# A change to a kernel

A Trainium2 kernel in raw Bass. Each change is traced through the code before it is run; then its result is given, and at the end why.

## The inputs

From the reference program:

~~~python
kernel_name = 'mk_decoder_preln_d1_seqx_r4_f0cea7'
~~~

The reference program's inputs, by name, type and shape:

~~~text
x: float32 [4, 1024, 256]
ctx_768: float32 [4, 77, 192]
L0_attn_W_in: float32 [1088, 256]
L0_attn_dw_weight: float32 [512, 4]
L0_attn_dw_bias: float32 [512]
L0_attn_W_bc: float32 [4096, 512]
L0_attn_W_out: float32 [256, 512]
L0_attn_skip: float32 [512]
L0_attn_A_log: float32 [32, 32]
L0_attn_dt_bias: float32 [32]
L0_xattn_wq: float32 [256, 256]
L0_xattn_bq: float32 [256]
L0_xattn_wk: float32 [192, 256]
L0_xattn_bk: float32 [256]
L0_xattn_wv: float32 [192, 256]
L0_xattn_bv: float32 [256]
L0_xattn_wo: float32 [256, 256]
L0_xattn_bo: float32 [256]
L0_ffn_sW1: float32 [1, 256, 1024]
L0_ffn_sb1: float32 [1, 1024]
L0_ffn_sW2: float32 [1, 1024, 256]
L0_ffn_sb2: float32 [1, 256]
L0_ffn_rW1: float32 [15, 256, 512]
L0_ffn_rb1: float32 [15, 512]
L0_ffn_rW2: float32 [15, 512, 256]
L0_ffn_rb2: float32 [15, 256]
L0_ffn_gW: float32 [256, 15]
L0_ffn_gb: float32 [15]
~~~

## The kernel

This version passes the check below. Parts that the changes do not touch are left out, as marked.

~~~python
from contextlib import ExitStack
import numpy as np
import concourse.bass as bass
from concourse import mybir
F32 = mybir.dt.float32
I32 = mybir.dt.int32
ALU = mybir.AluOpType
ACT = mybir.ActivationFunctionType
AX = mybir.AxisListType
P = 128
B, T, DM = 4, 1024, 256
NTOK = B * T
DI, H, N, DH = 512, 32, 32, 16
KCONV = 4
L = 64
CH = 4
UT = CH * L
NU = NTOK // UT
TT = UT // P
NT = NTOK // P
UPB = T // UT
G, J = 8, 4
LANES = G * CH
EPS_LN, EPS_BC = 1e-5, 1e-8
DT_MIN, DT_MAX, Y_MAX = 1e-4, 0.1, 0.106
class Signal:
    def __init__(self, sem, per):
        self.sem, self.per = sem, per
    def wait(self, eng, u, k):
        eng.wait_ge(self.sem, k if u is None else u * self.per + k)
def constants():
    c = {}
    c["ident"] = np.eye(P, dtype=np.float32)
    jn = np.arange(P) // N
    hn = jn[:, None] * G + np.arange(G)[None]
    c["sel"] = (hn[:, :, None] == np.arange(H)[None, None]).astype(np.float32)
    c["causal"] = (np.arange(L)[None] >= (np.arange(P) % L)[:, None]).astype(np.float32)
    r = np.ones((P, UT), np.float32)
    r[:, ::L] = 0
    c["resetm"] = r
    par = (np.arange(P) // 16) % 2
    c["parity"] = np.stack([par == 0, par == 1], 1).astype(np.float32)
    c["pick"] = np.tile(((np.arange(P) % 32)[:, None, None] == np.arange(4)[None, :, None]).astype(np.float32),
                        (1, 1, SK))
    c["onesz"] = np.tile((np.arange(32)[None] // DQ == np.arange(2)[:, None]).astype(np.float32)[None], (SK, 1, 1))
    c["allones"] = np.ones((P, P), np.float32)
    c["before"] = (np.arange(P)[:, None] < np.arange(P)[None]).astype(np.float32)
    c["thr"] = np.tile(np.arange(NTOK // RT, dtype=np.float32)[None] * RT, (P, 1))
    c["tids"] = np.arange(NRT + 2, dtype=np.float32)[None]
    c["padid"] = (NTOK + (np.arange(P)[:, None] * ZR + np.arange(ZR)[None]) % RT).astype(np.int32)
    c["tokid"] = (np.arange(NT)[None] * P + np.arange(P)[:, None]).astype(np.int32)
    return c
PT = 512
NPASS = NTOK // PT
PA = PT // P
PBANKS = 5
PAD = (KCONV - 1) * B
assert PA == B
def projection_order():
    order = [("xT", 0, k) for k in range(2)]
    for u in range(NPASS):
        order += [("val", u, m) for m in range(4)] + [("par", u, 0)]
        if u > 0:
            order += [("vt", u - 1, b) for b in range(B)]
        if u + 1 < NPASS:
            order += [("xT", u + 1, k) for k in range(2)]
        order += [("gate", u, m) for m in range(4)]
    return order + [("vt", NPASS - 1, b) for b in range(B)]
PRING = projection_order()
PIDX = {k: i for i, k in enumerate(PRING)}
def projections(nc, d, x, st, wbc):
    with ExitStack() as ctx:
        def sb(name, shape, dt=F32):
            return ctx.enter_context(nc.sbuf_tensor("p_" + name, shape, dt))
        def ps(name, shape):
            return ctx.enter_context(nc.psum_tensor("pp_" + name, shape, F32))
        def sem(name):
            return ctx.enter_context(nc.semaphore("p_" + name))
        ident = sb("ident", [P, P])
        win = sb("win", [P, 2, 2 * DI + 2 * H])
        convw = sb("convw", [P, 4, KCONV])
        convb = sb("convb", [P, 4])
# ... lines 83 to 92 left out
        valt = sb("valt", [P, 2, 4, PT])
        vtok = sb("vtok", [P, 2, B, 2, DI])
        sg = sb("sg", [P, 2, 4, PT])
        rawp = sb("rawp", [2 * H, PT])
        ring = ps("ring", [P, PBANKS, 512])
        w_loaded = sem("w_loaded")
        NW = 4
# ... lines 100 to 117 left out
        valt_out = [sem(f"valt_out{i}") for i in range(2)]
        step = sem("step")
        block = ctx.enter_context(nc.Block())
        @block.sync
# ... lines 122 to 131 left out
            def store_raw(u):
                sp.wait_ge(raw_ready, u + 1)
                for q in range(2):
                    sp.dma_start(st["raw"][q, u // 2, :, (u % 2) * PT:(u % 2 + 1) * PT],
                                 rawp[q * H:(q + 1) * H, :]).then_inc(raw_out, 16)
            def store_sg(u):
                sp.wait_ge(sg_ready, 4 * u + 4)
                for v in range(2):
                    sp.dma_start(st["sg"][2 * u + v], sg[:, u % 2, :, v * UT:(v + 1) * UT]).then_inc(sg_out[u % 2], 16)
            def store_valt(u):
                sp.wait_ge(valt_ready, 4 * u + 4)
                for v in range(2):
                    sp.dma_start(st["valt"][2 * u + v], valt[:, u % 2, :, v * UT:(v + 1) * UT]) \
                        .then_inc(valt_out[u % 2], 16)
            def store_vtok(u):
                sp.wait_ge(vtok_ready, 2 * B * (u + 1))
                for v in range(2):
                    for q in range(2):
                        sp.dma_start(st["vtok"][2 * u + v, q], vtok[v * L:(v + 1) * L, u % 2, :, q, :]) \
                            .then_inc(vtok_out[u % 2], 16)
# ... lines 152 to 182 left out
            def normed_turned(u):
                pe.wait_ge(xn_ready, u + 1)
                for k in range(2):
                    o = put(("xT", u, k))
                    for a in range(PA):
                        mm = pe.transpose(o[:, a * P:(a + 1) * P], xn[:, u % 2, a, k * P:(k + 1) * P], ident[:])
                    mm.then_inc(ring_full, 1)
# ... lines 190 to 202 left out
            def gates(u):
                for m in range(4):
                    o = put(("gate", u, m))
                    for k in range(2):
                        mm = pe.matmul(o, win[:, k, m * P:(m + 1) * P], xnt[:, u % 2, k, :],
                                       start=(k == 0), stop=(k == 1))
                    mm.then_inc(ring_full, 1)
            def values_turned(u):
                pe.wait_ge(valt_ready, 4 * u + 4)
                for b in range(B):
                    o = put(("vt", u, b))
                    for k in range(4):
                        mm = pe.transpose(o[:, k * P:(k + 1) * P],
                                          valt[:, u % 2, k, :].rearrange("p (t b) -> p t b", b=B)[:, :, b], ident[:])
                    mm.then_inc(ring_full, 1)
# ... lines 218 to 227 left out
        def _(act):
            act.wait_ge(init_ready, 1)
            act.wait_ge(stats_ready, 1)
            nc.scalar.activation(std[:, 0], mv[:, 0, :, 1], ACT.Sqrt, bias=epsln[:, 0:1]).then_inc(std_ready, 1)
            def take(key):
                n = PIDX[key]
                act.wait_ge(ring_full, n + 1)
                return ring[:, n % PBANKS, :]
            def normed_turned(u):
                for k in range(2):
                    o = take(("xT", u, k))
                    nc.scalar.copy(xnt[:, u % 2, k, :].rearrange("p (t b) -> p b t", b=B),
                                   o.rearrange("p (b t) -> p b t", b=B)).then_inc(xnt_ready, 1)
            def values(u):
                if u >= 2:
                    act.wait_ge(conv_ready, 4 * (u - 1) + 4)
                for m in range(4):
                    o = take(("val", u, m))
                    nc.scalar.copy(vraw[:, u % 2, m, PAD:], o).then_inc(vraw_ready, 1)
                o = take(("par", u, 0))
                if u > 0:
                    act.wait_ge(raw_out, 32 * u)
                nc.scalar.copy(rawp[:], o[0:2 * H, :]).then_inc(raw_ready, 1)
            def gates(u):
                if u >= 2:
                    act.wait_ge(sg_out[u % 2], 32 * (u // 2))
                for m in range(4):
                    o = take(("gate", u, m))
                    nc.scalar.activation(sg[:, u % 2, m, :], o, ACT.Silu).then_inc(sg_ready, 1)
            def convolved(u):
                if u >= 2:
                    act.wait_ge(valt_out[u % 2], 32 * (u // 2))
                for m in range(4):
                    act.wait_ge(conv_ready, 4 * u + m + 1)
                    nc.scalar.activation(valt[:, u % 2, m, :], cv[:, m, :], ACT.Silu).then_inc(valt_ready, 1)
            def values_turned(u):
                if u >= 2:
                    act.wait_ge(vtok_out[u % 2], 64 * (u // 2))
                for b in range(B):
                    o = take(("vt", u, b)).rearrange("p (x q e) -> p x q e", q=2, e=DH)
                    for q in range(2):
                        nc.scalar.copy(vtok[:, u % 2, b, q, :].rearrange("p (x q e) -> p x q e", q=2, e=DH)[:, :, q, :],
                                       o[:, :, q, :]).then_inc(vtok_ready, 1)
            normed_turned(0)
            for u in range(NPASS):
                values(u)
                if u == 0:
                    act.wait_ge(stats_ready, 2)
                    nc.scalar.activation(std[:, 1:].rearrange("p u a -> p (u a)"),
                                         mv[:, 1:, :, 1].rearrange("p u a -> p (u a)"), ACT.Sqrt,
                                         bias=epsln[:, 0:1]).then_inc(std_ready, 1)
                else:
                    values_turned(u - 1)
                if u + 1 < NPASS:
# ... lines 282 to 286 left out
        def _(dve):
            V = nc.vector
# ... lines 289 to 293 left out
            def link(ins):
                chain[0] += 1
                ins.then_inc(step, 1)
                dve.wait_ge(step, chain[0])
            def statistics(u0, u1, k):
                for u in range(u0, u1):
                    for a in range(PA):
                        ins = V.bn_stats(bst[:, u, a, :], xt[:, u, a, :])
                link(ins)
                for u in range(u0, u1):
                    for a in range(PA):
                        ins = V.bn_aggr(mv[:, u, a, :], bst[:, u, a, :])
                ins.then_inc(stats_ready, 1)
                dve.wait_ge(std_ready, k)
                link(V.reciprocal(rstd[:, u0:u1], std[:, u0:u1]))
            def normed(u):
                if u >= 2:
                    dve.wait_ge(xnt_ready, 2 * (u - 1))
                for a in range(PA):
                    ins = V.tensor_scalar(xn[:, u % 2, a, :], xt[:, u, a, :], mv[:, u, a, 0:1], rstd[:, u, a:a + 1],
                                          ALU.subtract, ALU.mult)
                ins.then_inc(xn_ready, 1)
            def convolution(u):
                for k in range(4):
# ... lines 318 to 323 left out
                    for q in range(3):
                        ins = V.scalar_tensor_tensor(cv[:, k, :], vraw[:, u % 2, k, q * B:q * B + PT],
                                                     convw[:, k, q:q + 1], cv[:, k, :], ALU.mult, ALU.add)
                        if q == 2:
                            ins.then_inc(conv_ready, 1)
                        else:
                            link(ins)
            dve.wait_ge(x_first, 16)
# ... lines 332 to 340 left out
GP = G // 2
UQ = NU // B
def mixer(nc, d, st, wbc, x, x1):
    with ExitStack() as ctx:
        def sb(name, shape, dt=F32):
            return ctx.enter_context(nc.sbuf_tensor(name, shape, dt))
        def ps(name, shape):
            return ctx.enter_context(nc.psum_tensor(name, shape, F32))
        def sem(name):
            return ctx.enter_context(nc.semaphore(name))
        ident = sb("ident", [P, P])
        sel = sb("sel", [P, G, H])
        causal = sb("causal", [P, L])
        resetm = sb("resetm", [P, UT])
        wout = sb("wout", [P, 4, DM])
        amat = sb("amat", [P, G])
        nega = sb("nega", [P, G])
        skip = sb("skip", [P, 4])
        one = sb("one", [P, 1])
        epsb = sb("epsb", [P, 1])
        phi = sb("phi", [P, L + 1, 2, 2, LANES])
        dtb = sb("dtb", [P, 1])
        coef = sb("coef", [P, 2, G, UT])
        uu = sb("uu", [P, 2, 2, LANES])
        pinv = sb("pinv", [P, G, UT])
        iqe = sb("iqe", [P, LANES])
        pend = sb("pend", [P, 2, LANES])
        em = sb("em", [P, 2, 2, LANES])
        valt = sb("valt", [P, 2, 4, UT])
        dub = sb("dub", [P, B, DI])
        sg = sb("sg", [P, 4, UT])
        xs = sb("xs", [P, 2, DM])
        bc = sb("bc", [P, GP, 4, 2, UT])
        sq = sb("sq", [P, 2, 2, UT])
        nr = sb("nr", [P, UT])
        pq = sb("pq", [P, 2, UT])
        fb = sb("fb", [P, 2, 2, UT])
# ... lines 378 to 380 left out
        km = sb("km", [P, J, UT])
        btt = sb("btt", [P, 2, B, P])
        hc = sb("hc", [P, GP, 2, 2, B, DH])
        hpad = sb("hpad", [P, 2, 2, B, 2 * DH])
        ring = ps("ring", [P, 2, 512])
        ssp = ps("ssp", [P, 512])
        kp = ps("kp", [P, J, 512])
        yp = ps("yp", [P, 512])
        raw_in = sem("raw_in")
        raw_ready = sem("raw_ready")
# ... lines 391 to 395 left out
        NW = 7
# ... lines 397 to 401 left out
        valt_in = sem("valt_in")
        dub_in = sem("dub_in")
        sg_in = sem("sg_in")
        x_in = sem("x_in")
        x_out = sem("x_out")
        fac_out = sem("fac_out")
        fb_in = sem("fb_in")
        fc_in = sem("fc_in")
        ring_full = sem("ring_full")
        bc_ready = sem("bc_ready")
        sq_ready = sem("sq_ready")
        sums_done = sem("sums_done")
        nr_root = sem("nr_root")
        nr_log = sem("nr_log")
        nr_ready = sem("nr_ready")
        fac_ready = sem("fac_ready")
        coef_ready = sem("coef_ready")
        evolved = sem("evolved")
        ln_ready = sem("ln_ready")
        cum_ready = sem("cum_ready")
        pinv_ready = sem("pinv_ready")
        in_ready = sem("in_ready")
        out_ready = sem("out_ready")
        bt_full = sem("bt_full")
        btt_ready = sem("btt_ready")
# ... lines 427 to 432 left out
        x1_ready = sem("x1_ready")
        step = sem("dve_step")
        def turns(v):
            return v.rearrange("p (t b) -> p t b", b=B)
        xv = x.rearrange("(b u q t) m -> u b t q m", b=B, q=2, t=L // 2)
        x1v = x1.rearrange("(b u q t) m -> u b t q m", b=B, q=2, t=L // 2)
        def par(u, q):
            return st["par"][u % UQ, q, H * (u // UQ):H * (u // UQ) + H]
# ... lines 441 to 446 left out
        def _(sp):
            def heads(v, j):
                return v.rearrange("(j g) t -> j g t", j=J)[j].unsqueeze(0).broadcast_to([N, G, v.shape[-1]])
            def load_coefs(u, i):
                for j in range(J):
                    sp.dma_start(coef[N * j:N * j + N, i], heads(par(u, 3 * i), j)).then_inc(w_in, 16)
            def load_ratio(u):
                for j in range(J):
                    sp.dma_start(pinv[N * j:N * j + N], heads(par(u, 4), j)).then_inc(r_in, 16)
            def load_small(u):
                for q in range(3):
                    sp.dma_start(pq[H * q:H * q + H, u % 2, :], par(u, q)).then_inc(pq_in, 16)
                for j in range(J):
                    sp.dma_start(iqe[N * j:N * j + N, :].rearrange("p (g b) -> p g b", b=B),
                                 heads(par(u, 2)[:, UT - B:UT], j)).then_inc(iqe_in, 16)
            def load_valt(u):
                sp.dma_start(valt[:, u % 2], st["valt"][u]).then_inc(valt_in, 16)
            def load_dub(u):
                sp.dma_start(dub[:], st["vtok"][u].rearrange("q s b m -> (q s) b m")).then_inc(dub_in, 16)
            def load_sg(u):
                sp.dma_start(sg[:], st["sg"][u]).then_inc(sg_in, 16)
            def load_x(u):
                for b in range(B):
                    sp.dma_start(xs[b::B], xv[u, b]).then_inc(x_in, 16)
            def store_x(u):
                sp.wait_ge(x1_ready, u + 1)
                for b in range(B):
                    sp.dma_start(x1v[u, b], xs[b::B]).then_inc(x_out, 16)
            def store_factors(n):
                sp.wait_ge(fac_ready, n + 1)
                sp.dma_start(st["fac"][n], nr[:]).then_inc(fac_out, 16)
            def load_factors(dst, signal, n, c0):
                gp = n % GP
                src = st["fac"][n].rearrange("(c j g i) t -> g j c (i t)", c=4, j=J, g=GP)[gp]
                for j in range(J):
                    sp.dma_start(dst[N * j:N * j + N].rearrange("p c i t -> p c (i t)"),
                                 src[j, c0:c0 + 2].unsqueeze(0).broadcast_to([N, 2, 2 * UT])).then_inc(signal, 16)
            def load_input_factors(n):
                if n > 0:
                    sp.wait_ge(in_ready, n)
                sp.wait_ge(fac_out, 16 * (n + 1))
                load_factors(fb, fb_in, n, 0)
            def load_output_factors(n):
                if n > 0:
                    sp.wait_ge(out_ready, n)
                load_factors(fc, fc_in, n, 2)
# ... lines 493 to 564 left out
        def _(pe):
            pe.wait_ge(w_loaded, 16 * NW)
            pe.wait_ge(set_ready, 2)
            def projected(u, gp, i):
                n = GP * u + gp
                p = 4 * n + i
                g, first = 2 * gp + i // 2, 2 * (i % 2)
                if gp == 0 and i == 0:
                    pe.wait_ge(valt_in, 16 * (u + 1))
                if p >= 2:
                    pe.wait_ge(sq_ready, p - 1)
                for v in range(2):
                    for k in range(4):
                        mm = pe.matmul(ring[:, p % 2, v * UT:(v + 1) * UT], wbc[:, k, g, first + v, :], valt[:, u % 2, k, :],
                                       start=(k == 0), stop=(k == 3))
                mm.then_inc(ring_full, 1)
            def summed(u, gp, half):
                n = GP * u + gp
                g = 2 * gp + half
                pe.wait_ge(sq_ready, 4 * n + 2 * half + 2)
                if half == 0 and n > 0:
                    pe.wait_ge(nr_root, n)
                for i in range(2):
                    for v in range(2):
                        c = 2 * i + v
                        mm = pe.matmul(ssp[H * c:H * c + H, 0:UT], sel[:, g, :], sq[:, i, v, :],
                                       start=(half == 0), stop=(half == 1))
                mm.then_inc(sums_done, 1)
            def inputs_turned(u, gp):
                n = GP * u + gp
                pe.wait_ge(in_ready, n + 1)
                if n > 0:
                    pe.wait_ge(km_ready, n)
                for v in range(2):
                    for b in range(B):
                        mm = pe.transpose(kp[:, v, b * P:(b + 1) * P],
                                          turns(bc[:, gp, v].rearrange("p i t -> p (i t)"))[:, :, b], ident[:])
                    mm.then_inc(bt_full, 1)
            def causal_products(u, gp):
                n = GP * u + gp
                pe.wait_ge(out_ready, n + 1)
                pe.wait_ge(btt_ready, 2 * n + 2)
                for b in range(B):
                    for v in range(2):
                        for i in range(2):
                            for j in range(J):
                                r = slice(N * j, N * j + N)
                                mm = pe.matmul(kp[L * i:L * i + L, j, b * L:(b + 1) * L],
                                               turns(bc[r, gp, v, i, :])[:, :, b],
                                               turns(bc[r, gp, 2 + v, i, :])[:, :, b],
                                               start=(v == 0), stop=(v == 1), skip_group_check=True)
                mm.then_inc(k_full, 1)
            def mixed_states(u, gp, more, un, gn):
                n = GP * u + gp
                pe.wait_ge(hpad_ready, 2 * n + 2)
                if gp == 0:
                    pe.wait_ge(dub_in, 16 * (u + 1))
                    if u > 0:
                        pe.wait_ge(x1_ready, u)
                else:
                    pe.wait_ge(post_ready, n)
                for b in range(B):
                    for i in range(2):
                        for v in range(2):
                            for j in range(J):
                                r = slice(N * j, N * j + N)
                                pe.matmul(yp[r, b * L:(b + 1) * L], hpad[r, v, i, b, :],
                                          turns(bc[r, gp, 2 + v, i, :])[:, :, b],
                                          start=(b == 0 and i == 0 and v == 0), stop=False, skip_group_check=True)
                    if b == 0 and more:
                        summed(un, gn, 1)
                for v in range(2):
                    for b in range(B):
                        for j in range(J):
                            q0 = (gp * J + j) * 2 * DH
                            o = yp[N * j:N * j + N, UT + v * P:UT + (v + 1) * P]
                            pe.matmul(o.rearrange("p (i b e) -> p b i e", i=2, b=B)[:, b],
                                      btt[:, v, b, N * j:N * j + N], dub[:, b, q0:q0 + 2 * DH],
                                      start=False, stop=True, skip_group_check=True)
            def mixed_values(u, gp):
                n = GP * u + gp
                pe.wait_ge(km_ready, n + 1)
                for b in range(B):
                    for j in range(J):
                        q0 = (gp * J + j) * 2 * DH
                        mm = pe.matmul(yp[N * j:N * j + N, b * L:(b + 1) * L], dub[:, b, q0:q0 + 2 * DH],
                                       km[:, j, b * L:(b + 1) * L], start=False, stop=True, skip_group_check=True)
                mm.then_inc(y_full, 1)
            def outputs(u):
                pe.wait_ge(post_ready, GP * u + GP)
                for q in range(2):
                    for k in range(4):
                        mm = pe.matmul(yp[:, q * DM:(q + 1) * DM], sg[:, k, q * P:(q + 1) * P], wout[:, k, :],
                                       start=(k == 0), stop=(k == 3), skip_group_check=True)
                mm.then_inc(o_full, 1)
# ... lines 660 to 667 left out
            for u in range(NU):
                for gp in range(GP):
                    un, gn = (u, GP - 1) if gp == 0 else (u + 1, gp - 1)
                    more = un < NU
                    inputs_turned(u, gp)
# ... lines 673 to 678 left out
                    if more:
                        projected(un, gn, 2)
                        summed(un, gn, 0)
                        projected(un, gn, 3)
                    mixed_states(u, gp, more, un, gn)
                    mixed_values(u, gp)
            outputs(NU - 1)
        @block.scalar
        def _(act):
            act.wait_ge(raw_in, 48)
            nc.scalar.activation(ey, ey, ACT.Exp, bias=dtb[:, 0:1]).then_inc(raw_ready, 1)
            nc.scalar.activation(th, th, ACT.Tanh, scale=0.5).then_inc(raw_ready, 1)
            act.wait_ge(w_loaded, 16 * NW)
            act.wait_ge(set_ready, 2)
            nc.scalar.activation(amat[:], nega[:], ACT.Exp).then_inc(set_ready, 1)
            act.wait_ge(set_ready, 3)
            nc.scalar.mul(nega[:], amat[:], -1.0).then_inc(set_ready, 1)
            act.wait_ge(set_ready, 4)
            def coefs(u):
                act.wait_ge(w_in, 128 * (u + 1))
                for g in range(G):
                    ins = nc.scalar.activation(coef[:, 0, g, :], coef[:, 0, g, :], ACT.Copy, scale=nega[:, g:g + 1])
                ins.then_inc(coef_ready, 1)
            def decays(u):
                act.wait_ge(r_in, 64 * (u + 1))
                for g in range(G):
                    nc.scalar.activation(pinv[:, g, :], pinv[:, g, :], ACT.Ln, bias=one[:, 0:1],
                                         scale=amat[:, g:g + 1]).then_inc(ln_ready, 1)
            def decayed(u):
                act.wait_ge(cum_ready, u + 1)
                nc.scalar.activation(pinv[:], pinv[:], ACT.Exp, scale=-1.0).then_inc(pinv_ready, 1)
            def projected(u, gp, i):
                n = GP * u + gp
                p = 4 * n + i
                g, first = 2 * gp + i // 2, 2 * (i % 2)
                act.wait_ge(ring_full, p + 1)
                o = ring[:, p % 2, :].rearrange("p (v t) -> p v t", v=2)
                nc.scalar.copy(bc[:, gp, first:first + 2, i // 2, :], o).then_inc(bc_ready, 1)
                if p >= 2:
                    act.wait_ge(sums_done, p // 2)
                nc.scalar.activation(sq[:, p % 2], o, ACT.Square).then_inc(sq_ready, 1)
            def norms(u, gp):
                n = GP * u + gp
                act.wait_ge(sums_done, 2 * n + 2)
                if n > 0:
                    act.wait_ge(fac_out, 16 * n)
                nc.scalar.activation(nr[:], ssp[:, 0:UT], ACT.Sqrt).then_inc(nr_root, 1)
                act.wait_ge(nr_root, n + 1)
                nc.scalar.activation(nr[:], nr[:], ACT.Ln, bias=epsb[:, 0:1]).then_inc(nr_log, 1)
                act.wait_ge(nr_log, n + 1)
                nc.scalar.activation(nr[:], nr[:], ACT.Exp, scale=-1.0).then_inc(nr_ready, 1)
            def inputs_turned(u, gp):
                n = GP * u + gp
                if n > 0:
                    act.wait_ge(y_full, n)
                for v in range(2):
                    act.wait_ge(bt_full, 2 * n + v + 1)
                    nc.scalar.copy(btt[:, v], kp[:, v, :].rearrange("p (b m) -> p b m", b=B)).then_inc(btt_ready, 1)
            def states(u, gp):
                if u > 0:
                    act.wait_ge(post_ready, GP * (u - 1) + gp + 1)
                if GP * u + gp >= 1:
                    act.wait_ge(y_full, GP * u + gp)
                for i in range(2):
                    nc.scalar.copy(hpad[:, :, i, :, i * DH:(i + 1) * DH], hc[:, gp, :, i]).then_inc(hpad_ready, 1)
            for gp in range(GP - 1):
                for i in range(4):
# ... lines 746 to 753 left out
            for u in range(NU):
                for gp in range(GP):
                    un, gn = (u, GP - 1) if gp == 0 else (u + 1, gp - 1)
                    more = un < NU
                    inputs_turned(u, gp)
# ... lines 759 to 774 left out
        def _(dve):
            V = nc.vector
            chain = [0]
            def mark(ins):
                chain[0] += 1
                ins.then_inc(step, 1)
                return chain[0]
            def need(k):
                dve.wait_ge(step, k)
            def link(ins):
                need(mark(ins))
            def rows(row, t0, g):
                return phi[:, t0:t0 + L, row, :, g * B:(g + 1) * B].rearrange("p t k b -> p k t b")
            def twice(v):
                return turns(v).unsqueeze(1).broadcast_to([P, 2, L, B])
            def split(v):
                return v.rearrange("p k (t b) -> p k t b", b=B)
            def spread(v):
                return v.unsqueeze(len(v.shape)).broadcast_to([*v.shape, DH])
            for i in range(2):
                V.memset(pq[:, i, :], 1.0)
            V.memset(hc[:], 0.0)
            V.memset(hpad[:], 0.0)
            V.memset(one[:], 1.0).then_inc(set_ready, 1)
            V.memset(epsb[:], EPS_BC).then_inc(set_ready, 1)
            def by_chunk(v):
                return v.rearrange("p (c t b) -> p c t b", c=UQ, b=B)
            V.memset(ones, 1.0)
            for c in range(UQ):
                ins = V.memset(by_chunk(qp)[:, c, 0, :], 1.0)
            link(ins)
            dve.wait_ge(raw_ready, 2)
            link(V.tensor_scalar(ey, ey, Y_MAX, None, ALU.min))
            link(V.tensor_scalar(yv, ey, 1.0 / 7, None, ALU.mult))
            for cst in (-1.0 / 6, 1.0 / 5, -1.0 / 4, 1.0 / 3, -1.0 / 2, 1.0):
                link(V.scalar_tensor_tensor(yv, yv, cst, ey, ALU.add, ALU.mult))
# ... lines 811 to 823 left out
            for c in range(UQ):
                s = slice(UT * c, UT * c + UT)
                V.tensor_tensor(yv[:, s], dt[:, s], qp[:, s], ALU.mult)
                link(V.reciprocal(th[:, s], qi[:, s]))
# ... lines 828 to 834 left out
            for i in range(2):
                for k in range(2):
                    ins = V.memset(phi[:, 0, i, k, :], 1.0 if i == k else 0.0)
            link(ins)
            last = [None, None]
            def evolve(u, t0, t1):
# ... lines 841 to 844 left out
                for t in range(t0, t1):
# ... lines 846 to 853 left out
                    for k in range(2):
                        need(made[k])
                        ins = V.tensor_tensor(phi[:, t + 1, :, k, :], phi[:, t, :, k, :], uu[:, k], ALU.add)
                        if t + 1 == L and k == 1:
                            ins.then_inc(evolved, 1)
                        else:
                            last[k] = mark(ins)
                need(chain[0])
            def accumulate(u):
                for h in range(2):
                    dve.wait_ge(ln_ready, G * u + B * h + B)
                    v = pinv[:, B * h:B * h + B, :].rearrange("p g (t b) -> p (g t) b", b=B)
                    for b in range(B):
                        ins = V.tensor_tensor_scan(v[:, :, b], resetm[:], v[:, :, b], 0.0, ALU.mult, ALU.add)
                ins.then_inc(cum_ready, 1)
            def factors(n):
                dve.wait_ge(nr_ready, n + 1)
                u = n // GP
                if n % GP == 0:
                    dve.wait_ge(pq_in, 48 * (u + 1))
                V.tensor_tensor(nr[:], nr[:], pq[:, u % 2, :], ALU.mult).then_inc(fac_ready, 1)
            def ends(u):
                dve.wait_ge(pinv_ready, u + 1)
                dve.wait_ge(iqe_in, 64 * (u + 1))
                link(V.tensor_copy(pend[:, 1, :].rearrange("p (g b) -> p g b", b=B), pinv[:, :, UT - B:UT]))
                link(V.tensor_tensor(pend[:, 0], pend[:, 1], iqe[:], ALU.mult))
                link(V.tensor_tensor(em[:], phi[:, L], pend[:].unsqueeze(2).broadcast_to([P, 2, 2, LANES]), ALU.mult))
# ... lines 881 to 924 left out
            def mask(u, gp):
                n = GP * u + gp
                dve.wait_ge(k_full, n + 1)
                if n > 0:
                    dve.wait_ge(y_full, n)
                V.tensor_tensor(km[:].rearrange("p j (b t) -> p j b t", b=B),
                                kp[:, :, 0:UT].rearrange("p j (b t) -> p j b t", b=B),
                                causal[:].unsqueeze(1).unsqueeze(1).broadcast_to([P, J, B, L]), ALU.mult) \
                    .then_inc(km_ready, 1)
# ... lines 934 to 953 left out
            def residual(u):
                dve.wait_ge(o_full, u + 1)
                dve.wait_ge(x_in, 16 * B * (u + 1))
                V.tensor_tensor(xs[:], yp[:].rearrange("p (q m) -> p q m", q=2), xs[:], ALU.add).then_inc(x1_ready, 1)
            evolve(0, 0, 16)
            factors(0)
# ... lines 960 to 1004 left out
def attention(nc, d, x, x1):
    st = {k: nc.dram_tensor(k + "_scratch", shape, dt).ap() for k, shape, dt in (
        ("raw", (2, B, H, T), F32), ("sg", (NU, P, 4, UT), F32), ("vtok", (NU, 2, L, B, DI), F32),
        ("valt", (NU, P, 4, UT), F32), ("par", (UQ, 5, P, UT), F32), ("fac", (NU * GP, P, UT), F32))}
    with nc.sbuf_tensor("wbc", [P, 4, G, 4, P], F32) as wbc:
        projections(nc, d, x, st, wbc)
        mixer(nc, d, st, wbc, x, x1)
SK, DC = 77, 192
DQ = DM // 16
XU = 512
XNU = NTOK // XU
XA = XU // P
XF = 3
def cross_ring():
    tiles = [("kT", 0), ("kT", 1), ("v", 0), ("v", 1), ("xT", 0, 0), ("xT", 0, 1), ("q", 0, 0), ("q", 0, 1)]
    for u in range(XNU):
        if u + 1 < XNU:
            tiles += [("xT", u + 1, 0), ("xT", u + 1, 1), ("q", u + 1, 0), ("q", u + 1, 1)]
        tiles.append(("mT", u))
        if u > 0:
            tiles += [("out", u - 1, 0), ("out", u - 1, 1)]
    return tiles + [("out", XNU - 1, 0), ("out", XNU - 1, 1)]
XRING = cross_ring()
XIDX = {k: i for i, k in enumerate(XRING)}
def cross_attention(nc, d, x1, xres, mv2):
    with ExitStack() as ctx:
        def sb(name, shape):
            return ctx.enter_context(nc.sbuf_tensor("x_" + name, shape, F32))
        def ps(name, shape):
            return ctx.enter_context(nc.psum_tensor("xp_" + name, shape, F32))
        def sem(name):
            return ctx.enter_context(nc.semaphore("x_" + name))
# ... lines 1037 to 1073 left out
        NW = 16
# ... lines 1075 to 1124 left out
            def put(key):
                i = XIDX[key]
                if i >= 2:
                    taken, k = emptied[XRING[i - 2]]
                    pe.wait_ge(taken, k)
                return ring[:, i % 2, :]
            def normed_turned(u, k):
                pe.wait_ge(xn_ready, u + 1)
                o = put(("xT", u, k))
                for a in range(XA):
                    mm = pe.transpose(o[:, a * P:(a + 1) * P], xn[:, a, k * P:(k + 1) * P], ident[:])
                mm.then_inc(ring_full, 1)
            def queries(u, m):
                pe.wait_ge(xnt_ready, 2 * u + 2)
                o = put(("q", u, m))
                for k in range(2):
                    mm = pe.matmul(o, wq[:, k, m * P:(m + 1) * P], xnt[:, k, :], start=(k == 0), stop=(k == 1))
                mm.then_inc(ring_full, 1)
# ... lines 1143 to 1155 left out
            def largest_turned(u):
                pe.wait_ge(mx_ready, 4 * u + 4)
                o = put(("mT", u))
                for a in range(XA):
                    mm = pe.transpose(o[:, a * P:(a + 1) * P], mx[:, a].rearrange("p r e -> p (r e)"), ident[:])
                mm.then_inc(ring_full, 1)
# ... lines 1162 to 1188 left out
            def outputs(u, i):
                pe.wait_ge(ot_ready, 2 * u + 2)
                o = put(("out", u, i))
                for a in range(2):
                    c = (2 * i + a) * P
                    for m in range(2):
                        mm = pe.matmul(o[:, a * DM:(a + 1) * DM], ot[:, u % 2, m, c:c + P], wo[:, m, :],
                                       start=(m == 0), stop=(m == 1))
                mm.then_inc(ring_full, 1)
# ... lines 1198 to 1241 left out
        def _(act):
            act.wait_ge(w_loaded, 16 * NW)
            act.wait_ge(set_ready, 5)
            def take(key):
                i = XIDX[key]
                act.wait_ge(ring_full, i + 1)
                return ring[:, i % 2, :]
            def roots(n0, n1, count):
                act.wait_ge(stat_ready, count)
                nc.scalar.activation(std[:, n0:n1], mv[:, n0:n1, 1], ACT.Sqrt, bias=epsln[:, 0:1]) \
                    .then_inc(std_ready, 1)
            def normed_turned(u, k):
                o = take(("xT", u, k))
                nc.scalar.copy(xnt[:, k, :], o).then_inc(xnt_ready, 1)
            def queries(u, m):
                o = take(("q", u, m))
                nc.scalar.activation(qt[:, u % 2, m, :], o, ACT.Identity, bias=bq[:, m:m + 1]).then_inc(qt_ready, 1)
            for m in range(2):
                o = take(("kT", m))
                nc.scalar.activation(kraw[:, m].rearrange("p b s -> p (b s)"), o[:, 0:B * SK], ACT.Identity,
                                     bias=bk[:, m:m + 1]).then_inc(kraw_ready, 1)
            for i in range(2):
                o = take(("v", i))
# ... lines 1265 to 1292 left out
        def _(dve):
            V = nc.vector
            chain = [0]
            def link(ins):
                chain[0] += 1
                ins.then_inc(chain_ready, 1)
                dve.wait_ge(chain_ready, chain[0])
# ... lines 1300 to 1317 left out
            def roots(n0, n1, count):
                dve.wait_ge(std_ready, count)
                link(V.reciprocal(rstd[:, n0:n1], std[:, n0:n1]))
            def normed(u):
                if u > 0:
                    dve.wait_ge(ring_full, XIDX[("xT", u - 1, 1)] + 1)
                for a in range(XA):
                    n = XA * u + a
                    ins = V.tensor_scalar(xn[:, a, :], xres[:, n, :], mv[:, n, 0:1], rstd[:, n:n + 1],
                                          ALU.subtract, ALU.mult)
                ins.then_inc(xn_ready, 1)
                dve.wait_ge(xn_ready, u + 1)
                xr = xres[:, XA * u:XA * u + XA, :]
                link(V.tensor_tensor(xr, xr, bob[:].unsqueeze(1).broadcast_to([P, XA, DM]), ALU.add))
            def largest(u, a):
                dve.wait_ge(s_full, 4 * u + a + 1)
                if a == 0 and u > 0:
                    dve.wait_ge(ring_full, XIDX[("mT", u - 1)] + 1)
                V.tensor_reduce(mx[:, a, :, 0:4], sc[:, :, 0:4 * SK].rearrange("p r (q k) -> p r q k", q=4),
                                AX.X, ALU.max).then_inc(mx_ready, 1)
            def divided(u, m):
                dve.wait_ge(o_done, 4 * u + 2 * m + 2)
                link(V.reciprocal(rec[:], sump[:]))
                V.tensor_tensor(ot[:, u % 2, m, :], op[:], rec[:], ALU.mult).then_inc(ot_ready, 1)
            def residual(u, i):
                dve.wait_ge(ring_full, XIDX[("out", u, i)] + 1)
                n = XA * u + 2 * i
                V.tensor_tensor(xres[:, n:n + 2, :], ring[:, XIDX[("out", u, i)] % 2, :]
                                .rearrange("p (a m) -> p a m", a=2), xres[:, n:n + 2, :], ALU.add) \
                    .then_inc(x2_ready, 1)
            def next_stats(u, i, count):
                dve.wait_ge(x2_ready, 2 * u + i + count)
                n0, n1 = XA * u + 2 * i, XA * u + 2 * (i + count)
                for n in range(n0, n1):
                    ins = V.bn_stats(bst2[:, n, :], xres[:, n, :])
                link(ins)
                for n in range(n0, n1):
                    V.bn_aggr(mv2[:, n, :], bst2[:, n, :])
# ... lines 1356 to 1386 left out
NE, TOPK, FF = 15, 3, 512
RT = 256
NRT = (TOPK * NTOK + NE * (RT - 1)) // RT
NROW = (NRT + 2) * RT
XP = 24
XW = DM + 2
NFILL = 16
ZR = NROW // P // NFILL
NB = NTOK // 512
def experts(nc, d, xres, mv, out):
    with ExitStack() as ctx:
        def sb(name, shape, dt=F32):
            return ctx.enter_context(nc.sbuf_tensor("f_" + name, shape, dt))
        def ps(name, shape):
            return ctx.enter_context(nc.psum_tensor("fp_" + name, shape, F32))
        def sem(name):
            return ctx.enter_context(nc.semaphore("f_" + name))
        xg = nc.dram_tensor("xg_scratch", (NROW, XW), F32).ap()
        ident = sb("ident", [P, P])
        before = sb("before", [P, P])
# ... lines 1407 to 1441 left out
        first = sb("first", [P, NE])
# ... lines 1443 to 1456 left out
        yp = ps("y", [P, 4, 512])
        w_loaded = sem("w_loaded")
        NW = 9
# ... lines 1460 to 1475 left out
        step = sem("step")
# ... lines 1477 to 1519 left out
            def load_weights(t, par):
                e = sp.value_load(te[0:1, bass.ds(t, 1)], min_val=0, max_val=NE - 1)
                sp.dma_start(w1[:, par], d["W1"][bass.ds(e, 1)].rearrange("a (k p) f -> p (a k) f", p=P)) \
                    .then_inc(w_in[par], 16)
                sp.dma_start(w2[:, par], d["W2"][bass.ds(e, 1)].rearrange("a (k p) f -> p (a k) f", p=P)) \
                    .then_inc(w_in[par], 16)
                sp.dma_start(b1[:, par], d["b1"][bass.ds(e, 1)].rearrange("a p f -> p (a f)")).then_inc(w_in[par], 16)
            def load_rows(t, par):
                sp.dma_start(xr[:, par], xgv[t]).then_inc(xr_in[par], 16)
# ... lines 1529 to 1595 left out
            def hidden(e, nb):
                s = 2 * nb + e
                for f in range(4):
                    if s > 0:
                        pe.wait_ge(h_ready, 4 * (s - 1) + f + 1)
                    for k in range(2):
                        mm = pe.matmul(hp[:, f, :], ws1[:, e, k, f * P:(f + 1) * P],
                                       xnt[:, k, nb * 512:(nb + 1) * 512], start=(k == 0), stop=(k == 1))
                    mm.then_inc(h_full, 1)
            def outputs(e, nb):
                pe.wait_ge(h_ready, 4 * (2 * nb + e) + 4)
                if e == 0 and nb >= 2:
                    pe.wait_ge(y_used, nb - 1)
                for a in range(4):
                    for f in range(4):
                        mm = pe.matmul(yp[:, 2 * (nb % 2) + a // 2, (a % 2) * DM:(a % 2 + 1) * DM],
                                       hT[:, e, f, a * P:(a + 1) * P], ws2[:, e, f, :],
                                       start=(e == 0 and f == 0 and a % 2 == 0), stop=(e == 1 and f == 3),
                                       skip_group_check=True)
                mm.then_inc(y_done, 1)
            def gates_turned(n, nb, bank):
                for a in range(4):
                    mm = pe.transpose(hp[0:NE + 1, bank, a * P:(a + 1) * P], gate[:, 4 * nb + a, :], ident[:])
                mm.then_inc(gt_full, 1)
            def gate_bias(n, nb, alone):
                pe.wait_ge(gt_ready, n + 1)
                for a in range(4):
                    mm = pe.matmul(yp[:, 2 * (nb % 2) + a // 2, (a % 2) * DM:(a % 2 + 1) * DM],
                                   gt[:, n % 2, a * P:(a + 1) * P], b2[:],
                                   start=(alone and a % 2 == 0), stop=True, skip_group_check=True)
                mm.then_inc(b_done, 1)
# ... lines 1627 to 1669 left out
            def turn(par):
                for k in range(2):
                    for a in range(2):
                        mm = pe.transpose(yp[:, 2 + par, k * RT + a * P:k * RT + (a + 1) * P],
                                          xr[:, par, a, k * P:(k + 1) * P], ident[:])
                mm.then_inc(xrt_full, 1)
# ... lines 1676 to 1698 left out
        def _(act):
            act.wait_ge(eps_ready, 1)
            nc.scalar.activation(std[:], mv[:, :, 1], ACT.Sqrt, bias=epsln[:, 0:1]).then_inc(std_ready, 1)
            for i in range(NT):
                act.wait_ge(xt_full, i + 1)
# ... lines 1704 to 1706 left out
            for r in range(2):
                act.wait_ge(lgt_full, r + 1)
                nc.scalar.activation(lgt[:, r, :], yp[:, 2 + r, :], ACT.Identity, bias=gb[:, 0:1]).then_inc(lgt_ready, 1)
            act.wait_ge(ws_in, 96)
            def hidden(e, nb):
                if nb > 0:
                    act.wait_ge(y_done, 2 * (nb - 1) + e + 1)
                for f in range(4):
                    act.wait_ge(h_full, 4 * (2 * nb + e) + f + 1)
                    nc.scalar.activation(hT[:, e, f, :], hp[:, f, :], ACT.Gelu,
                                         bias=bs1[:, e, f:f + 1]).then_inc(h_ready, 1)
            def gates_turned(n, bank):
                act.wait_ge(gt_full, n + 1)
                if n >= 2:
                    act.wait_ge(b_done, n - 1)
                nc.scalar.copy(gt[:, n % 2, :], hp[0:NE + 1, bank, :]).then_inc(gt_ready, 1)
            hidden(0, 0)
            for r in range(2):
                act.wait_ge(lg_full, r + 1)
                nc.scalar.copy(lg[:, 16 * r:16 * r + 16, :].rearrange("p (c a) e -> p c a e", c=4),
                               yp[:, r, :].rearrange("p (a c e) -> p c a e", a=4, c=4)[:, :, :, 0:NE]).then_inc(lg_ready, 1)
            hidden(1, 0)
            act.wait_ge(cent_ready, 1)
            nc.scalar.activation(lg[:], lg[:], ACT.Exp).then_inc(prob_ready, 1)
            hidden(0, 1)
            act.wait_ge(cum_full, 1)
# ... lines 1733 to 1744 left out
            def turned(par):
                nc.scalar.copy(xrt[:, par], yp[:, 2 + par, :].rearrange("p (k t) -> p k t", k=2)) \
                    .then_inc(xrt_ready, 1)
            act.wait_ge(xrt_full, 1)
            turned(0)
            with act.Fori(0, NRT // 2) as i:
                for par in range(2):
                    t = 2 * i + par
                    act.wait_ge(yr_full, t + 1)
                    for f in range(4):
                        act.wait_ge(hr_full, t * 4 + f + 1)
                        nc.scalar.activation(hT[:, par, f, 0:RT], hp[:, f, 0:RT], ACT.Gelu,
                                             bias=b1[:, par, f:f + 1]).then_inc(hr_ready, 1)
                    act.wait_ge(xrt_full, t + 2)
                    turned(1 - par)
        @block.vector
        def _(dve):
            V = nc.vector
            chain = [0]
            def link(ins):
                chain[0] += 1
                ins.then_inc(step, 1)
                dve.wait_ge(step, chain[0])
            V.memset(epsln[:], EPS_LN).then_inc(eps_ready, 1)
            V.memset(pr[:], -1.0)
# ... lines 1770 to 1786 left out
            def per(v, k):
                return v.unsqueeze(2).broadcast_to([P, v.shape[1], k])
            def each(v, k):
                return v.unsqueeze(1).broadcast_to([v.shape[0], k, v.shape[1]])
            def accumulate(nb):
                xr4 = xres[:, 4 * nb:4 * nb + 4, :].rearrange("p (b a) m -> p b (a m)", b=2)
                V.tensor_tensor(xr4, yp[:, 2 * (nb % 2):2 * (nb % 2) + 2, :], xr4, ALU.add).then_inc(y_used, 1)
            link(V.tensor_reduce(mx[:], lg[:], AX.X, ALU.max))
            V.tensor_tensor(lg[:], lg[:], per(mx[:], NE), ALU.subtract).then_inc(cent_ready, 1)
# ... lines 1796 to 1822 left out
            V.tensor_scalar(te[:], tef[:], NE - 1.0, None, ALU.min).then_inc(te_ready, 1)
            link(V.tensor_scalar(first[:], incl[:, 0:NE], float(RT), 1.0, ALU.mult, ALU.add))
            link(V.tensor_tensor(sv[:], cum, off[:, 0:NT, :], ALU.add))
            link(V.tensor_tensor(sv[:], sv[:], each(first[:], NT), ALU.add))
            link(V.tensor_tensor(sv[:], sv[:], mask[:], ALU.mult))
            for n in range(NT):
# ... lines 1829 to 1846 left out
            def weighted(t, par, i):
                dve.wait_ge(xr_in[par], i * 16 + 16)
                V.tensor_copy(meta[:, par], xr[:, par, :, DM:DM + 2]).then_inc(meta_ready, 1)
                dve.wait_ge(meta_ready, t + 1)
                dve.wait_ge(yr_full, t + 3)
                for a in range(2):
                    V.tensor_scalar(yr[:, par, a, :], yp[:, par, a * DM:(a + 1) * DM], meta[:, par, a, 1:2], None,
                                    ALU.mult).then_inc(yr_ready, 1)
            for par in range(2):
                weighted(par, par, 0)
            with dve.Fori(0, NRT // 2 - 1) as i:
                for par in range(2):
                    dve.wait_ge(yr_out[par], i * 32 + 32)
                    weighted(2 * i + (par + 2), par, i + 1)
def program(nc, d, out):
    x1 = nc.dram_tensor("x1_scratch", (NTOK, DM), F32).ap()
    attention(nc, d, d["x"].rearrange("b t m -> (b t) m"), x1)
    with nc.sbuf_tensor("xres", [P, NT, DM], F32) as xres, nc.sbuf_tensor("mv2", [P, NT, 2], F32) as mv2:
        cross_attention(nc, d, x1, xres, mv2)
        experts(nc, d, xres, mv2, out)
def layouts(inputs):
    r = {"x": inputs["x"]}
    gp, j, i, e = np.unravel_index(np.arange(DI), (G // 2, J, 2, DH))
    chan = ((2 * gp + i) * J + j) * DH + e
    w = np.asarray(inputs["L0_attn_W_in"])
    rows = (np.arange(G)[None] * J + np.arange(J)[:, None]).reshape(-1)
    order = np.concatenate([chan, DI + chan, 2 * DI + 2 * rows, 2 * DI + 2 * rows + 1])
    r["W_in"] = w[order].T
    w = np.asarray(inputs["L0_attn_W_bc"]).reshape(G, J, 4, N, DI)[..., chan]
    r["W_bc"] = w.transpose(0, 2, 1, 3, 4).reshape(H * 4 * N, DI).T
    r["W_out"] = np.asarray(inputs["L0_attn_W_out"]).T[chan]
    r["conv_bias"] = np.asarray(inputs["L0_attn_dw_bias"])[chan].reshape(4, P).T
    r["dw_weight"] = np.asarray(inputs["L0_attn_dw_weight"])[chan]
    r["skip"] = np.asarray(inputs["L0_attn_skip"])[chan].reshape(4, P).T
    r["A_states"] = np.asarray(inputs["L0_attn_A_log"]).reshape(G, J * N).T
    r["dt_bias_b"] = np.tile(np.asarray(inputs["L0_attn_dt_bias"])[rows], B)[:, None]
    r["ctxT"] = np.asarray(inputs["ctx_768"]).transpose(0, 2, 1)
    for k in ("wq", "wk", "wv", "wo"):
        r[k] = inputs["L0_xattn_" + k]
    r["bv"] = np.asarray(inputs["L0_xattn_bv"])[None]
    r["bo"] = np.tile(np.asarray(inputs["L0_xattn_bo"])[None], (P, 1))
    for k in ("bq", "bk"):
        r[k] = np.asarray(inputs["L0_xattn_" + k]).reshape(2, P).T
    ffn = {k[7:]: np.asarray(v) for k, v in inputs.items() if k.startswith("L0_ffn_")}
    r["gW"], gb = np.zeros((DM, 32), np.float32), np.zeros((4, 32), np.float32)
    r["gW"][:, :NE], gb[:, :NE] = ffn["gW"], ffn["gb"]
    r["gb"] = gb.reshape(P, 1)
    sw1 = ffn["sW1"][0].reshape(DM, 2, FF).transpose(1, 0, 2)
    r["W1"] = np.concatenate([ffn["rW1"], sw1])
    r["W2"] = np.concatenate([ffn["rW2"], ffn["sW2"][0].reshape(2, FF, DM)])
    r["b1"] = np.concatenate([ffn["rb1"], ffn["sb1"][0].reshape(2, FF)]).reshape(NE + 2, 4, P).transpose(0, 2, 1)
    r["b2"] = np.concatenate([ffn["rb2"], ffn["sb2"]])
    r.update(constants())
    return {k: np.ascontiguousarray(v) for k, v in r.items()}
def kernel(**inputs):
# ... lines 1902 to 1907 left out
    for name, a in layouts(inputs).items():
        arrays[f"in_{name}_dram"] = a
        args[name] = nc.dram_tensor(f"in_{name}_dram", a.shape, _mybir.dt.from_np(a.dtype), kind="ExternalInput").ap()
    out = nc.dram_tensor("out_0_dram", (B, T, DM), F32, kind="ExternalOutput").ap()
# ... lines 1912 to 1915 left out
~~~

## The check

Each version is built for the chip and then run in the instruction-level simulator with its race detector on. The run must end, and the outputs must be finite and agree with the reference within bounds. A version can fail by a data race, a semaphore race, a deadlock, NaN or inf, wrong values, a read of memory that it has not written, or a refusal by the build. The simulator fills memory that was never written with NaN and refuses most reads of bytes that still belong to an earlier tile.

## Change 1, to the kernel above

~~~diff
--- before.py
+++ after.py
@@ -600,6 +600,8 @@
                         mm = pe.transpose(kp[:, v, b * P:(b + 1) * P],
                                           turns(bc[:, gp, v].rearrange("p i t -> p (i t)"))[:, :, b], ident[:])
                     mm.then_inc(bt_full, 1)
+            def place(i, j):
+                return (j + 2 * i) % J
             def causal_products(u, gp):
                 n = GP * u + gp
                 pe.wait_ge(out_ready, n + 1)
@@ -609,7 +611,7 @@
                         for i in range(2):
                             for j in range(J):
                                 r = slice(N * j, N * j + N)
-                                mm = pe.matmul(kp[L * i:L * i + L, j, b * L:(b + 1) * L],
+                                mm = pe.matmul(kp[L * i:L * i + L, place(i, j), b * L:(b + 1) * L],
                                                turns(bc[r, gp, v, i, :])[:, :, b],
                                                turns(bc[r, gp, 2 + v, i, :])[:, :, b],
                                                start=(v == 0), stop=(v == 1), skip_group_check=True)
@@ -624,11 +626,11 @@
                 else:
                     pe.wait_ge(post_ready, n)
                 for b in range(B):
-                    for i in range(2):
-                        for v in range(2):
+                    for v in range(2):
+                        for i in range(2):
                             for j in range(J):
-                                r = slice(N * j, N * j + N)
-                                pe.matmul(yp[r, b * L:(b + 1) * L], hpad[r, v, i, b, :],
+                                r, c = slice(N * j, N * j + N), N * place(i, j)
+                                pe.matmul(yp[c:c + N, b * L:(b + 1) * L], hpad[r, v, i, b, :],
                                           turns(bc[r, gp, 2 + v, i, :])[:, :, b],
                                           start=(b == 0 and i == 0 and v == 0), stop=False, skip_group_check=True)
                     if b == 0 and more:
@@ -636,10 +638,12 @@
                 for v in range(2):
                     for b in range(B):
                         for j in range(J):
-                            q0 = (gp * J + j) * 2 * DH
                             o = yp[N * j:N * j + N, UT + v * P:UT + (v + 1) * P]
+                            first, second = 2 * place(0, j), 2 * place(1, j) + 1
+                            step = second - first
+                            own = dub[:, b, gp * P:(gp + 1) * P].rearrange("p (c e) -> p c e", e=DH)
                             pe.matmul(o.rearrange("p (i b e) -> p b i e", i=2, b=B)[:, b],
-                                      btt[:, v, b, N * j:N * j + N], dub[:, b, q0:q0 + 2 * DH],
+                                      btt[:, v, b, N * j:N * j + N], own[:, first:second + (1 if step > 0 else -1):step, :],
                                       start=False, stop=True, skip_group_check=True)
             def mixed_values(u, gp):
                 n = GP * u + gp
@@ -1866,8 +1870,8 @@
         experts(nc, d, xres, mv2, out)
 def layouts(inputs):
     r = {"x": inputs["x"]}
-    gp, j, i, e = np.unravel_index(np.arange(DI), (G // 2, J, 2, DH))
-    chan = ((2 * gp + i) * J + j) * DH + e
+    gp, c, i, e = np.unravel_index(np.arange(DI), (G // 2, J, 2, DH))
+    chan = ((2 * gp + i) * J + (c + 2 * i) % J) * DH + e
     w = np.asarray(inputs["L0_attn_W_in"])
     rows = (np.arange(G)[None] * J + np.arange(J)[:, None]).reshape(-1)
     order = np.concatenate([chan, DI + chan, 2 * DI + 2 * rows, 2 * DI + 2 * rows + 1])
~~~

### Trace

1. The diff, hunk by hunk.
 - `place(i, j) = (j + 2 * i) % J` is new, a Python helper.
 - `causal_products`: the bank of `kp` becomes `place(i, j)`. Operands and flags stay.
 - `mixed_states`, first nest: the loops become b, v, i, j. The output quadrant of `yp` becomes `N * place(i, j)`, while the operands stay on rows `N*j`.
 - `mixed_states`, second nest: the moving operand becomes a two-chunk view `own[...]` of `dub`. Output and weights stay.
 - `layouts`: `chan` is permuted, so i=1 heads sit at c with j=(c+2)%4.
 - No semaphore, wait or allocation changes.

2. Channel order. Position (gp, c, i, e) holds head `(2*gp+i)*J + (c+2i)%J`. `place` is its own inverse for J=4: i=0 gives 0,1,2,3 and i=1 gives 2,3,0,1. Head (i=1, j=0) therefore sits at c=2, since (2+2)%4=0. The same `chan` indexes W_in, W_bc, conv, skip and W_out, so value, gate and output rows move together. The rows of dt and of `A_states` keep `rows` and (j n), which index partitions by j and not by channel. This is consistent.

3. Does `mixed_values` still pair values with their kernels? It reads `dub[:, b, q0:q0+32]` with q0=(gp*4+c)*32 and `km[:, c, ...]`. `values_turned` on ScalarE copies only parity q of (x q e) into `vtok[..., q, :]`, so partitions q*64.. carry the i=q channels (the zeroing of the other parity is in omitted lines and is unaffected). Rows 64..127 of bank 2 need the kernel of head (i=1, j=0). `causal_products` writes (1,0) to `kp[64:128, 2, ...]`. For c=1, i=1 the head is j=3 and place(1,3)=1. Each of the 8 half-banks is written once per b. The mask uses the same causal pattern for every j and both halves. Values agree.

4. PSUM flags in `causal_products`. Start is v==0, stop v==1, and the region is the bank over two quadrants. For b=0, (v=0, i=1, j=0) clears the bits of bank 2, quadrants 2-3; v=1 at the same target adds. At b=1 the start clears the bits of b=0's finished sums but not their data. Bank 2 now receives row tile 2 into quadrants 0-1 and row tile 0 into quadrants 2-3. The Trainium skill's PSUM page measured collisions per bank × quadrant, and these are distinct quadrants, though the vendor guide it quotes is stricter. The printed `yp` writes before the change already put four row tiles into one bank at distinct quadrants, and that version ran clean under this check. This place closes.

5. State update slice. `own` has 8 chunks of 16, chunk = 2c+i. j=0: first 0, second 5, step 5, slice 0:6:5 gives 0,5. j=1: 2:8:5 gives 2,7. j=2: first 4, second 1, step -3, slice 4:0:-3 gives 4,1. j=3: 6:2:-3 gives 6,3. These are (c=j, i=0) and (c=place(1,j), i=1), the channels of j. The view is [128, 2, 16] and the output view is [32, 2, 16]. Offsets stay inside the 128 columns, and dim 0 alone steps partitions. A negative element step fits start address and step pairs, and SBUF reads with a backward step were measured on VectorE; whether the builder's slicing takes a negative step is not printed. That is a residual risk of refusal, not a finding.

6. Names. `step` and `first` become locals of `mixed_states`. The outer semaphore `step = sem("dve_step")` is read in the vector block's `mark` and `need`, which are other functions, so it is not shadowed there. No read of `step` precedes its assignment inside `mixed_states`. `c` is likewise local.

7. Flags in the first nest of `mixed_states`. At b=0, v=0, i=0 the matmuls j=0..3 start quadrants 0..3. Then i=1 with j=0..3 goes to quadrants 2,3,0,1 with start False, after all four starts in program order. `hpad` holds `hc` only in columns i*DH..i*DH+16, the other 16 being zero by the memset, so (i,e) rows of quadrant c sum head (0,c) and head (1,(c+2)%4). The arithmetic is right if the writes are ordered.

8. Are they ordered? Before: `yp[r, ...]` with `hpad[r, ...]`, so row tile j wrote only quadrant j, all on array tile (32j, 32j). After: at b=0, v=0 the stream is
 - (rows 0-31 → q0), (32-63 → q1), (64-95 → q2), (96-127 → q3),
 - (rows 0-31 → q2), (32-63 → q3), (64-95 → q0), (96-127 → q1).

 Matmul 3 and matmul 5 both write `yp[64:96, 0:64]`, the same 64 fp32 columns of one bank, from row tiles 2 and 0. There is no wait between them: the nest's only waits are on `hpad_ready`, `dub_in`, `x1_ready` or `post_ready`, all before it, plus those within `summed` after b=0.

9. Does TensorE order close it? The tensor engine page of the Trainium skill says that matmuls on different tiles run concurrently, starting about 4 ns apart, and that their starts and ends keep program order. That does not prevent overlap: 64 columns take at least about 27 ns at 2.4 GHz, so matmul 5, two issues after matmul 3, streams while 3 is still writing. The PSUM page states that two TensorE writes from different row tiles of one tiling mode into one bank × quadrant collide, error 1004 at 4 or more fp32 columns. Here there are 64.

10. Middle and last trips. At b=1, v=1 the same pairs hit columns 64..127; at b=3, columns 192..255. Switching v also brings row tile 0 back to quadrant 0 soon after row tile 2 wrote it in i=1. `summed` uses 128-row matmuls into `ssp` and only separates b=0 from b=1 when `more`. Every (u, gp) repeats this, from u=0, gp=0.

11. Remaining neighbours. The second nest and `mixed_values` use 128-row operands, covering all row groups, with output quadrants as before. Cross-engine waits on `kp` stay whole: `km_ready`, `btt_ready` and `k_full` cover all four banks, so moving i=1 among banks exposes nothing.

12. Weighing. Layout, banks, flags and slices agree, so wrong values from mapping are unlikely. The standing fault is step 8: unordered accumulations from row tiles j and j+2 into one `yp` bank × quadrant, on every trip from the first. It counts as a PSUM bank conflict if the race detector follows row tiles. The negative slice is a lesser risk of refusal. The forecast is a data race in `mixed_states`, with a pass possible if the detector treats the TensorE queue as ordered.

Verdict before the run: it fails with a data race (chance of passing: 34 in 100).

### Result

The version failed with a data race.

~~~text
PsumBankConflict: PSUM bank conflict (core 0): PE WRITE(yp) and the earlier PE WRITE(yp) both use PSUM bank 7, partitions 64-95, and nothing orders them: the earlier instruction is PE instruction #567 and engine PE is only synchronized with PE instructions through #480. PSUM collision: two Tensor Engine matmuls from different row tiles (stationary operands at SBUF partitions 64 and 0, tiling mode 32x32) write the same PSUM bank quadrant (partitions 64-95 and 64-95) without ordering. The PE array runs different row tiles of one tiling mode concurrently; on trn2 this is NRT error 1004 (PSUM_COLLISION) at 4 or more fp32 columns per matmul and silently wrong sums at 1-2 columns.
Prior Instruction I-3227 :  PE Matmult out=[dt.float32@yp_set+32768:[[512, 32], [1, 64]]] in=[dt.float32@bc_set+525312:[[8192, 32], [4, 64]], dt.float32@hpad_set+32768:[[512, 32], [1, 32]]] start_tensor_calc=True stop_tensor_calc=False tile_size=(32, 32) tile_position=(64, 64) 
Current Instruction I-3229 :  PE Matmult out=[dt.float32@yp_set+32768:[[512, 32], [1, 64]]] in=[dt.float32@bc_set+1280:[[8192, 32], [4, 64]], dt.float32@hpad_set+128:[[512, 32], [1, 32]]] start_tensor_calc=False stop_tensor_calc=False tile_size=(32, 32) tile_position=(0, 64) 
~~~

## Trying a fix

Step 8 found this: `yp` in bank 7, partitions 64-95, is written by I-3227 at `tile_position=(64, 64)`, then I-3229 at `(0, 64)`, both over 64 columns. A repair needs a completion wait between the i=0 and i=1 writes; making i outermost lets one serve.

~~~diff
--- before.py
+++ after.py
@@ -424,4 +424,5 @@
         out_ready = sem("out_ready")
         bt_full = sem("bt_full")
+        straight_done = sem("straight_done")
         btt_ready = sem("btt_ready")
         k_full = sem("k_full")
@@ -626,14 +627,19 @@
                 else:
                     pe.wait_ge(post_ready, n)
-                for b in range(B):
-                    for v in range(2):
-                        for i in range(2):
+                for i in range(2):
+                    if i == 1:
+                        pe.wait_ge(straight_done, n + 1)
+                    for b in range(B):
+                        for v in range(2):
                             for j in range(J):
                                 r, c = slice(N * j, N * j + N), N * place(i, j)
-                                pe.matmul(yp[c:c + N, b * L:(b + 1) * L], hpad[r, v, i, b, :],
-                                          turns(bc[r, gp, 2 + v, i, :])[:, :, b],
-                                          start=(b == 0 and i == 0 and v == 0), stop=False, skip_group_check=True)
-                    if b == 0 and more:
-                        summed(un, gn, 1)
+                                mm = pe.matmul(yp[c:c + N, b * L:(b + 1) * L], hpad[r, v, i, b, :],
+                                               turns(bc[r, gp, 2 + v, i, :])[:, :, b],
+                                               start=(b == 0 and i == 0 and v == 0), stop=False,
+                                               skip_group_check=True)
+                        if i == 0 and b == 0 and more:
+                            summed(un, gn, 1)
+                    if i == 0:
+                        mm.then_inc(straight_done, 1)
                 for v in range(2):
                     for b in range(B):
~~~

Within each i, one row tile owns each `yp` quadrant, and the increment on the last i=0 matmul covers the earlier ones, which complete in order. The count rises once per n, so n + 1 is exact. Starts still precede every accumulation, and `summed` runs once. The later nests are full-row as before. Remaining risks are values from the backward slice, a new ordering complaint against those nests, or something in left-out lines; all look smaller than the cured fault. Chance of passing: 86 in 100.

The patched version passed the check.

The run confirms that one completion wait per `mixed_states` call removes the conflict and that values hold with `place` and the backward slice kept; it was not run on a chip. It cures the fault. Given up: overlap between the i=0 and i=1 matmuls, and the change's b, v, i, j order. "A repair needs a completion wait" is too narrow: writing each row tile to its own quadrant, without `place` there, also removes the conflict. That alone would put the i=1 heads in the wrong quadrants for the new `chan`, so the channel order and the other uses of `place` would have to go back too, which undoes the change. That variant was not run.

## Why change 1 failed

The deciding rule is in the message and in the Trainium skill's PSUM page: unordered writes from different row tiles of one tiling mode into one bank × quadrant collide. Before the change `yp[r, ...]` took `hpad[r, ...]`, so row tile j alone wrote quadrant j in this nest.

A chip would be harmed: 64 fp32 columns is above the 4 at which the page measured the error (this kernel on a chip: not run).

The trace in hindsight. Step 8 decided it, and step 9 gave the right rule.

Step 3 is false where it says "Each of the 8 half-banks is written once per b": v=0 and v=1 both write it, so it is twice, the second adding. The mapping still holds, as the patched version's pass bears out. Step 3 also leaned on left-out lines for the zeroing of the other parity.

Step 5's doubt about a negative slice step is settled for build and simulator: the patched version keeps it and passed. It also keeps step 4's distinct quadrants in one `kp` bank, which the check accepted.

To carry over. When a change alters the operand rows, the output partitions or the bank of row-tiled matmuls, list for each PSUM bank × quadrant which row tiles write it. Two different row tiles of one tiling mode with no completion wait between them can collide there even on one TensorE queue.
